# A change to a kernel

A Trainium2 kernel in Tile for eight cores. Each change is traced through the code before it is run; then its result is given, and at the end why.

## The inputs

From the reference program:

~~~python
kernel_name = 'mk_conv_preact_d2_conv_nhwc768_r2_c73782'
~~~

The reference program's inputs, by name, type and shape, before any split over the cores:

~~~text
x: bfloat16 [2, 48, 48, 384]
L0_conv_registers: bfloat16 [16, 384]
L0_conv_qkv_w: bfloat16 [1152, 384]
L0_conv_qkv_b: bfloat16 [1152]
L0_conv_out_w: bfloat16 [384, 384]
L0_conv_out_b: bfloat16 [384]
L1_conv_qkv_w: bfloat16 [1152, 384]
L1_conv_qkv_b: bfloat16 [1152]
L1_conv_proj_w: bfloat16 [384, 384]
L1_conv_proj_b: bfloat16 [384]
L1_conv_rel_pos_h: bfloat16 [63, 32]
L1_conv_rel_pos_w: bfloat16 [63, 32]
~~~

## The kernel

This version passes the check below. Parts that the changes do not touch are left out, as marked.

~~~python
import contextlib
import numpy as np
import ml_dtypes
from concourse import bass, mybir
BF = mybir.dt.bfloat16
F32 = mybir.dt.float32
I32 = mybir.dt.int32
ALU = mybir.AluOpType
AF = mybir.ActivationFunctionType
AX = mybir.AxisListType
C = 384
NH = 12
TOK = 576
NTOK = 2304
BR, BC = 4, 16
NBLK = 9
NK = 236
KT = 118
SCALE = float(1.0 / np.sqrt(32.0))
def input_shard_spec():
    return {}
def _onehot_np():
    pat = np.zeros((2, 64, 18, 16, 8), np.float32)
    for tt in range(18):
        e = (tt % 6) % 2
        for i in range(15):
            pat[:, 32 + i, tt, i, :] = 1.0
        for jj in range(8):
            pat[:, 47 + 8 * e + jj, tt, :, jj] = 1.0
        pat[:, 63, tt] = 1.0
    return pat.reshape(128, NTOK).astype(ml_dtypes.bfloat16)
def _select_np():
    sel = np.zeros((128, 4, 9, 64), np.float32)
    for j in range(4):
        a_, b_, d = [32 * ((j + n) % 4) for n in (1, 2, 3)]
        def add(k, base, hi, col, val):
            if k < 47:
                sel[(base + k) if k < 32 else (d + hi + k - 32), j, g, col] += val
        for g in range(9):
            a, bp = g // 3, g % 3
            for c in range(32):
                sel[32 * j + c, j, g, c] = 1.0
            for i in range(15):
                add(16 * a + i, a_, 2, 32 + i, 1.0)
                add(16 * a + 15, a_, 2, 32 + i, -1.0)
            for jj in range(16):
                add(16 * bp + jj, b_, 17, 47 + jj, 1.0)
                add(16 * a + 15, a_, 2, 47 + jj, 1.0)
            sel[d, j, g, 63] = 1.0
    return sel.reshape(128, 4 * 9 * 64).astype(ml_dtypes.bfloat16)
def _blocks():
    out = []
    for rb in range(3):
        for cb in range(3):
            out.append((4 * rb, 16 * cb, 4 * rb, min(max(16 * cb - 3, 0), 26)))
    return out
def _mask_np():
    m = np.zeros((4, KT, NBLK, 2, 64), np.float32)
    for c in range(4):
        for bi, (qr, qc, kr, kc) in enumerate(_blocks()):
            q = np.arange(64)
            qh, qw = 12 * c + qr + q // 16, qc + q % 16
# ... lines 63 to 72 left out
def _group_np():
    ch = np.arange(C).reshape(3, 128).T
    g = (ch[:, :, None] // 12 == np.arange(32)).astype(np.float32)
    gt = np.zeros((128, C), np.float32)
    gt[:32] = np.arange(C)[None, :] // 12 == np.arange(32)[:, None]
    bm = (np.arange(128)[:, None] // 32 == np.arange(4)).astype(np.float32)
    return np.ascontiguousarray(np.concatenate([g.reshape(128, 96) / 12.0, gt, bm], 1))
def _blockones_np():
    p = np.arange(128) // 32
    same = p[:, None] == p[None, :]
    turned = (p[:, None] + 3) % 4 == p[None, :]
    return np.concatenate([np.eye(128), same, turned], 1).astype(ml_dtypes.bfloat16)
CUT = 64
HEADROOM = 70.0
TINY = 1e-35
LOST = 1e-30
PAIRS = [(0, 1), (2, 3), (4, 5), (6, 7), (8, 9), (10, 11)]
TT1 = [(0, 128), (128, 128), (256, 128), (384, 64), (448, 128)]
ALLC = [list(range(8))]
def kernel(tc, ins, outs):
    nc = tc.nc
    consts = {
        "onehot": nc.inline_tensor(_onehot_np(), name="c_onehot"),
        "select": nc.inline_tensor(_select_np(), name="c_select"),
        "mask": nc.inline_tensor(_mask_np(), name="c_mask"),
        "group": nc.inline_tensor(_group_np(), name="c_group"),
        "ident": nc.inline_tensor(_blockones_np(), name="c_ident"),
    }
    pid = nc.partition_id()
    with tc.sbuf_pool(name="flags", bufs=1) as fp:
        bad = fp.tile([1, 1], I32, name="bad")
        _forward(tc, ins, outs, consts, pid, bad, False)
        flag = nc.values_load(bad[:], min_val=0, max_val=128)
        with tc.If(flag > 0):
            _forward(tc, ins, outs, consts, pid, None, True)
def _forward(tc, ins, outs, consts, pid, bad, slow):
# ... lines 109 to 112 left out
    with contextlib.ExitStack() as st:
        E = mybir.EngineType
        per = st.enter_context(tc.sbuf_pool(name="per", bufs=1))
        l0 = contextlib.ExitStack()
        p0 = l0.enter_context(tc.sbuf_pool(name="p0", bufs=1))
        r0 = l0.enter_context(tc.sbuf_pool(name="r0", bufs=3))
        ps0 = l0.enter_context(tc.tile_pool(name="ps0", bufs=2, space=bass.MemoryType.PSUM))
        pools = {"p": ps0}
        def ps_s2():
            return ps0.tile([128, 1024], F32, name="T", tag="T")
        def ps_m():
            return pools["p"].tile([128, 512], F32, name="M", tag="M", bufs=4 if pools["p"] is ps0 else 2)
        idb = per.tile([128, 384], BF, name="idb")
        nc.sync.dma_start(out=idb[:], in_=consts["ident"][:, :])
        ident = idb[:, 0:128]
        bones = idb[:, 128:256]
        turned = idb[:, 256:384]
        every = [per.tile([128, 8, TOK], BF, name=f"every{i}") for i in range(3)]
        scr = [e[:].rearrange("p a c -> p (a c)") for e in every]
        kaug = [per.tile([128, NTOK], BF, name=f"kaug{h}") for h in range(6)]
        def stage(h):
            return kaug[h][:].rearrange("p (t c) -> p t c", t=6)
        xin = stage(1)[0:96]
        w0raw, w1raw = [stage(5), stage(4)], [stage(3), stage(2)]
        xh0 = p0.tile([72, 2, C], BF, name="xh0")
        xh1 = p0.tile([72, 2, C], BF, name="xh1")
        nc.sync.dma_start(
            out=xin, in_=xf[bass.ds(pid * TOK, TOK), :].rearrange("(t p) c -> p t c", p=96)
        )
        nc.sync.dma_start(
            out=xh0[:],
            in_=xf[bass.ds(((pid + 7) & 7) * TOK + 432, 144), :].rearrange("(t p) c -> p t c", p=72),
        )
        nc.sync.dma_start(
# ... lines 147 to 149 left out
        def load_raw(eng, qkv, out, raw):
            src = ins[qkv][:, :].rearrange("(t p) c -> p t c", p=128)
            eng.dma_start(out=raw[0][:, 0:3, :], in_=src[:, 0:3, :])
            eng.dma_start(out=raw[0][:, 3:6, :], in_=src[:, 3:6, :])
            eng.dma_start(out=raw[1][:, 0:3, :], in_=src[:, 6:9, :])
            eng.dma_start(out=raw[1][:, 3:6, :], in_=ins[out][:, :].rearrange("(t p) c -> p t c", p=128))
        load_raw(nc.sync, "L0_conv_qkv_w", "L0_conv_out_w", w0raw)
        gall = per.tile([128, 484], F32, name="gall")
        nc.sync.dma_start(out=gall[:], in_=consts["group"][:, :])
        regs = p0.tile([16, C], BF, name="regs")
        nc.sync.dma_start(out=regs[:], in_=ins["L0_conv_registers"][:, :])
        braw = p0.tile([24, 128], BF, name="braw")
# ... lines 162 to 166 left out
        mask = p0.tile([KT, NBLK, 128], BF, name="mask")
# ... lines 168 to 170 left out
        rph = p0.tile([63, 2, 4, 32], BF, name="rph")
# ... lines 172 to 174 left out
        ab = per.tile([128, 60, 128], BF, name="ab")
        ones = per.tile([1, 128], BF, name="ones")
        onesf = p0.tile([128, 128], F32, name="onesf")
        v0 = p0.tile([KT, 2 * NBLK, NH, 33], BF, name="v0")
        vs = p0.tile([128, 7, NH, 33], BF, name="vs")
        dv = l0.enter_context(tc.tile_pool(name="dv", bufs=1, space=bass.MemoryType.DRAM))
        vd = [dv.tile([n, NH * 33], BF, name=f"vd{i}") for i, n in enumerate((480, 672))]
# ... lines 182 to 185 left out
        xraw = p0.tile([128, 3, 864], BF, name="xraw")
# ... lines 187 to 202 left out
        def pack_stats(bs, pool, tag, ncol):
            mv = pool.tile([128, 3, 2], F32, name="mv" + tag)
            pay = pool.tile([128, ncol], F32, name="pay" + tag)
            p3 = pay[:, 0:6].rearrange("p (a b) -> p a b", b=2)
            for kt in range(3):
                nc.vector.bn_aggr(mv[:, kt, :], bs[:, kt, :, :].rearrange("p a b -> p (a b)"))
            nc.vector.tensor_tensor(p3[:, :, 1], mv[:, :, 0], mv[:, :, 0], ALU.mult)
            nc.vector.tensor_copy(p3[:, :, 0], mv[:, :, 0])
            nc.vector.tensor_tensor(p3[:, :, 1], p3[:, :, 1], mv[:, :, 1], ALU.add)
            return pay
        half = per.tile([128, 2], F32, name="half")
        nc.gpsimd.memset(half[:], 0.5)
        def root(v):
            nc.gpsimd.tensor_tensor(v, v, half[:, 0 : v.shape[1]], ALU.pow)
        eps_t = {}
        for e in (1e-5, 1e-30):
            eps_t[e] = per.tile([128, 1], F32, name=f"eps{len(eps_t)}")
            nc.vector.memset(eps_t[e][:], e)
        def busy0(n):
            m = ps_m()
            for _ in range(n):
                nc.tensor.matmul(m[:], ident, w0[:, 0, 0:512], start=True, stop=True)
        def group_norm(allst, pool, tag, eps, times_r, busy=None, mid=None):
            tot = pool.tile([128, 6], F32, name="tot" + tag)
            nc.vector.tensor_reduce(
                tot[:], allst[:, bass.ds(pid & 4, 4), 0:6].rearrange("p r f -> p f r"), AX.X, ALU.add
            )
            g = ps_m()
            for kt in range(3):
                nc.tensor.matmul(
                    g[0:32, 0:2], gall[:, 32 * kt : 32 * kt + 32], tot[:, 2 * kt : 2 * kt + 2],
                    start=kt == 0, stop=kt == 2,
                )
            if mid:
                mid(0)
            g32 = pool.tile([32, 2], F32, name="g32" + tag)
            nc.vector.tensor_scalar(g32[:], g[0:32, 0:2], 0.25, None, ALU.mult)
            m, e2 = g32[:, 0:1], g32[:, 1:2]
            v = pool.tile([32, 2], F32, name="var" + tag)
            nc.vector.scalar_tensor_tensor(v[:, 0:1], m, m, e2, ALU.mult, ALU.subtract)
            nc.vector.tensor_scalar(v[:, 0:1], v[:, 0:1], 0.0, None, ALU.min)
            nc.scalar.activation(v[:, 0:1], v[:, 0:1], AF.Sqrt, scale=-1.0, bias=eps_t[eps][0:32, :])
            if mid:
                mid(1)
            nc.vector.reciprocal(g32[:, 1:2], v[:, 0:1])
            if times_r:
                nc.vector.scalar_tensor_tensor(g32[:, 0:1], m, -1.0, g32[:, 1:2], ALU.mult, ALU.mult)
            else:
                nc.vector.tensor_scalar(g32[:, 0:1], m, -1.0, None, ALU.mult)
            hl = pool.tile([32, 2, 2], BF, name="hl" + tag)
            nc.vector.tensor_copy(hl[:, 0, :], g32[:])
            nc.vector.tensor_tensor(hl[:, 1, :], g32[:], hl[:, 0, :], ALU.subtract)
            if busy:
                busy(3)
            for ot in range(3):
                nc.tensor.matmul(
                    g[:, 8 + 4 * ot : 12 + 4 * ot], gtb[:, 128 * ot : 128 * ot + 128],
                    hl[:].rearrange("p a b -> p (a b)"), start=True, stop=True,
                )
            gs = pool.tile([128, 3, 2], F32, name="gs" + tag)
            g4 = g[:, 8:20].rearrange("p (a b c) -> p a b c", a=3, b=2)
            nc.vector.tensor_copy(gs[:], g4[:, :, 0, :])
            nc.vector.tensor_tensor(gs[:], gs[:], g4[:, :, 1, :], ALU.add)
            return gs[:, :, 1], gs[:, :, 0]
        gtb = per.tile([32, C], BF, name="gtb")
        nc.gpsimd.tensor_copy(gtb[:], gall[0:32, 96:480])
        tab = per.tile([128, 1], F32, name="tab")
        nc.scalar.activation(tab[:], eps_t[1e-5][:], AF.Sqrt)
        st0 = per.tile([128, 8, 6], F32, name="st0")
        st1 = per.tile([128, 8, 7], F32, name="st1")
        bs0 = p0.tile([128, 3, 2, 6], F32, name="bs0")
# ... lines 274 to 297 left out
        w0 = p0.tile([128, 3, 1536], BF, name="w0")
        load_wt(w0raw, w0, [nc.scalar.copy] * 3, (0, 1))
        bias = per.tile([128, 24], F32, name="bias")
        bcol = per.tile([128, 24], BF, name="bcol")
# ... lines 302 to 306 left out
        xn = p0.tile([128, 3, 880], BF, name="xn")
# ... lines 308 to 312 left out
        def bias_row(w, bv, bo, name):
# ... lines 314 to 322 left out
            row = per.tile([1, C], BF, name=name)
# ... lines 324 to 335 left out
        kall = p0.tile([128, 3, 880], BF, name="kall")
        qall = p0.tile([128, 3, TOK], BF, name="qall")
        amx = p0.tile([128, 2, 3], F32, name="amx")
        def gather(dst, src, bi, eng):
            _, _, kr, kc = blocks[bi]
            d = dst[:].rearrange("p k (t x) -> p k t x", t=2)
            for kt in range(3):
                s = src[:, kt, 0:864].rearrange("p (r c) -> p r c", c=48)[:, kr : kr + 10, kc : kc + 22]
                eng.tensor_copy(
                    d[:, kt, :, 0:110].rearrange("p t (r c) -> p t r c", c=22),
                    s.rearrange("p (t r) c -> p t r c", t=2),
                )
            eng.tensor_copy(d[:, :, :, 110:118], src[:, :, 864:880].rearrange("p k (t x) -> p k t x", t=2))
# ... lines 349 to 367 left out
        def v_load(bi):
            _, _, kr, kc = blocks[bi]
            for t in range(2):
                d = vd[min(kr, 1)][0:1]
                tok = (kr + 5 * t - 4 * min(kr, 1)) * 48 + kc
                src = bass.AP(d.tensor, d.offset + tok * 396, [[48 * 396, 5], [396, 22], [1, 396]])
                nc.sync.dma_start(out=v0[0:110, 2 * bi + t].rearrange("p h e -> p (h e)"), in_=src)
        for hg in range(3):
# ... lines 376 to 378 left out
            if hg == 1:
                vr = p0.tile([16, NH, 33], BF, name="vr")
# ... lines 381 to 430 left out
        prod = p0.tile([128, 3, 4], F32, name="prod")
# ... lines 432 to 440 left out
        shift0 = p0.tile([128, 1], F32, name="shift0")
        nc.vector.tensor_reduce(shift0[:], m[:, 0:12], AX.X, ALU.min)
        nc.vector.tensor_scalar(shift0[:], shift0[:], HEADROOM, None, ALU.add)
        min0 = per.tile([128, 5], F32, name="min0")
        nc.vector.memset(min0[:], 1.0)
        xk = per.tile([128, 3, 18, 128], BF, name="xk")
        x1 = per.tile([128, 3, TOK + 2], BF, name="x1")
        xsend = p0.tile([128, 3, TOK], BF, name="xsend")
        kblks = {}
        for bi in range(NBLK):
            kblks[bi] = r0.tile([128, 3, NK], BF, name="kblk", tag="kblk", bufs=NBLK)
# ... lines 452 to 456 left out
        def load_onehot(h):
            g = gate[0]
            nc.vector.tensor_copy(kaug[h][0:1, 0:1], g[0:1, 0, 0:1])
            nc.sync.dma_start(out=kaug[h][:], in_=consts["onehot"][:, :])
        sel = per.tile([128, 4, 9, 64], BF, name="sel")
        def load_sel():
            nc.vector.tensor_copy(sel[0:1, 0, 0, 0:1], gate[0][0:1, 0, 0:1])
            nc.sync.dma_start(out=sel[:], in_=consts["select"][:, :].rearrange("p (a b c) -> p a b c", a=4, b=9))
        def q_of(j, hg, bi):
            qr, qc, _, _ = blocks[bi]
            q = qall[32 * j : 32 * j + 32, hg, :].rearrange("p (r c) -> p r c", c=48)
            return q[:, qr : qr + 4, qc : qc + 16]
        def l0_scores(bi, kblk):
            ps = []
            for jj in range(2):
# ... lines 472 to 484 left out
                p = r0.tile([KT, 2, 384], BF, name="p0t", tag="p0t", bufs=6)
# ... lines 486 to 488 left out
        def l0_mask(bi, p):
            pv = p[:].rearrange("p a (h b) -> p (a h) b", b=128)
            nc.vector.tensor_tensor(pv, pv, mask[:, bi, :].unsqueeze(1).to_broadcast([KT, 6, 128]), ALU.mult)
        def l0_scores_slow(bi, kblk):
# ... lines 493 to 496 left out
            neg = r0.tile([64, NK], F32, name="negs", bufs=1)
# ... lines 498 to 502 left out
            ps = [r0.tile([KT, 2, 384], BF, name="p0t", tag="p0t", bufs=6) for _ in range(2)]
            for hg in range(3):
                for j in range(4):
                    qc = r0.tile([128, 64], BF, name="qcs", bufs=2)
                    P = slice(32 * j, 32 * j + 32)
# ... lines 508 to 510 left out
                    sm = r0.tile([64, NK], F32, name="sms", bufs=2)
                    nc.vector.tensor_tensor(sm[:], m[0:64, 0:NK], neg[:], ALU.add)
                    mx = r0.tile([64, 1], F32, name="mxs", bufs=2)
                    nc.vector.tensor_reduce(mx[:], sm[:], AX.X, ALU.max)
                    nc.vector.tensor_scalar(sm[:], sm[:], mx[:], None, ALU.subtract)
                    e = r0.tile([64, NK], BF, name="es", bufs=2)
# ... lines 517 to 523 left out
        def l0_pv(o, b2, bi, ps):
            for h in range(NH):
                hg, j = h // 4, h % 4
                for t in range(2):
                    nc.tensor.matmul(
                        o[64 * b2 : 64 * b2 + 64, 33 * h : 33 * h + 33],
                        ps[j // 2][:, j % 2, (hg * 2 + t) * 64 : (hg * 2 + t + 1) * 64],
                        v0[:, 2 * bi + t, h, :],
                        start=t == 0,
                        stop=t == 1,
                    )
        def l0_norm(o, ip, n):
            ov = o[:n, 0 : 33 * NH].rearrange("p (h e) -> p h e", e=33)
            rc = r0.tile([128, NH], F32, name="rc0")
# ... lines 538 to 541 left out
            on = r0.tile([128, C], BF, name="on0")
# ... lines 543 to 549 left out
        def l0_turn(n, on):
            m = ps_m()
            mb = m[:].bitcast(BF)
            for kt in range(3):
                nc.tensor.transpose(mb[:, kt * 128 : kt * 128 + n], on[:n, kt * 128 : kt * 128 + 128], ident[:n, :n])
            return mb
        def l0_ot(n, mb, copy):
            ot_ = r0.tile([128, 3, 128], BF, name="oT0")
            copy(ot_[:, :, 0:n], mb[:, 0:384].rearrange("p (a b) -> p a b", a=3)[:, :, 0:n])
            return ot_
        def l0_proj(n, ot_):
            m = ps_m()
            for ot in range(3):
                for kt in range(3):
                    nc.tensor.matmul(
                        m[:, ot * 128 : ot * 128 + n],
                        w0[:, kt, 1152 + ot * 128 : 1280 + ot * 128],
                        ot_[:, kt, 0:n],
                        start=kt == 0,
                        stop=kt == 2,
                    )
            return m
        def l0_add(bis, m):
            for b2, bi in enumerate(bis):
                qr, qc, _, _ = blocks[bi]
                def blk(ap):
                    return ap.rearrange("p k (r c) -> p k r c", c=48)[:, :, qr : qr + 4, qc : qc + 16]
                a = m[:, 0:384].rearrange("p (k n) -> p k n", k=3)[:, :, 64 * b2 : 64 * b2 + 64]
                nc.vector.tensor_tensor(
                    blk(x1[:, :, 0:TOK]), a.rearrange("p k (r c) -> p k r c", c=16), blk(xraw[:, :, 144:720]), ALU.add
                )
        w1 = per.tile([128, 3, 1536], BF, name="w1")
        ext = per.tile([128, 2, 96], BF, name="ext")
        rev = per.tile([128, 2, 64], BF, name="rev")
        exh = per.tile([128, 60], BF, name="exh")
        relb = per.tile([128, 2], F32, name="relb")
        def l1_consts_a():
            load_wt(w1raw, w1, [nc.scalar.copy, nc.vector.tensor_copy, nc.scalar.copy])
            load_onehot(2)
            load_onehot(3)
# ... lines 590 to 604 left out
        def l1_consts_b():
            rq = p0.tile([128, 2, 64], BF, name="rq")
            nc.vector.tensor_tensor(rq[:, :, 0:63], rev[:, :, 0:63], rev[:, :, 0:63], ALU.mult)
            m = ps_m()
            for n in range(2):
                nc.tensor.matmul(m[:, 64 * n : 64 * n + 63], bones, rq[:, n, 0:63], start=True, stop=True)
            nc.vector.tensor_reduce(
                relb[:], m[:, 0:128].rearrange("p (a b) -> p a b", a=2)[:, :, 0:63], AX.X, ALU.max
            )
            nc.vector.tensor_scalar(relb[:], relb[:], 4.0, 1e-30, ALU.mult, ALU.max)
            root(relb[:])
            nc.gpsimd.tensor_tensor(relb[:, 0:1], relb[:, 0:1], relb[:, 1:2], ALU.add)
        def l1_consts_ab(j):
            P = slice(32 * j, 32 * j + 32)
            a, b, d = [32 * ((j + n) % 4) for n in (1, 2, 3)]
            def win(s, n, off, w):
                return bass.AP(s.tensor, s.offset + off, [list(s.ap[0]), [1, n], [1, w]])
            def last(s, n, w):
                return bass.AP(s.tensor, s.offset + 47, [list(s.ap[0]), [1, n], [0, w]])
# ... lines 624 to 637 left out
        obc = p0.tile([128, 3], F32, name="obc")
# ... lines 639 to 645 left out
        with tc.collective(replica_groups=ALLC, shared_outs=[st1[:]] + [e[:] for e in every], sems=4) as cc:
            incs = []
            def send_rows(i):
                t = slice(192 * i, 192 * i + 192)
                for kt in range(3):
                    nc.scalar.copy(
                        xsend[:, i, 192 * kt : 192 * kt + 192].rearrange("p (b v j) -> p v b j", v=4, j=8),
                        x1[:, kt, t].rearrange("p (v b j) -> p v b j", v=4, j=8),
                    )
                incs.append(
                    cc.remote_dma_broadcast_einops(
                        every[i][:], xsend[:, i, :], remote_sem=cc.sems[i], repeat="R p f -> S p R f"
                    )
                )
            bs1 = per.tile([128, 3, 3, 6], F32, name="bs1")
            def stats_rows(i):
                for kt in range(3):
                    nc.vector.bn_stats(bs1[:, kt, i, :], x1[:, kt, 192 * i : 192 * i + 192])
# ... lines 664 to 709 left out
            pay1 = pack_stats(bs1, per, "1", 7)
            nc.vector.tensor_reduce(pay1[:, 6:7], min0[:], AX.X, ALU.min)
            inc1 = cc.remote_dma_broadcast_einops(
                st1[:], pay1[:], remote_sem=cc.sems[3], repeat="R p f -> S p R f"
# ... lines 714 to 721 left out
        l0.close()
        p1 = st.enter_context(tc.sbuf_pool(name="p1", bufs=1))
        r1 = st.enter_context(tc.sbuf_pool(name="r1", bufs=2))
        pools["p"] = st.enter_context(tc.tile_pool(name="pp", bufs=1, space=bass.MemoryType.PSUM))
        def ps_s():
            return pools["p"].tile([128, 1024], F32, name="S", tag="S", bufs=2)
        def ps_o():
            return pools["p"].tile([128, 512], F32, name="O", tag="O", bufs=2)
        v1 = p1.tile([128, 18, 6, 96], BF, name="v1")
        hr = p1.tile([128, 1], F32, name="hr")
        nc.gpsimd.memset(hr[:], HEADROOM)
        def tile_piece(R, i, copy):
            u = 3 * R + i
            copy(
                xk[:, :, 6 * (u // 4) : 6 * (u // 4) + 6, 32 * (u % 4) : 32 * (u % 4) + 32],
                every[i][:, bass.ds((pid & 4) + R, 1), :].rearrange("p a (k b w) -> p (a k) b w", k=3, w=32),
            )
        for R in range(4):
            tile_piece(R, 0, nc.vector.tensor_copy)
        pieces = [lambda R=R: tile_piece(R, 1, nc.vector.tensor_copy) for R in range(4)]
        bq = per.tile([128, 3], F32, name="bq")
        nc.vector.tensor_scalar(bq[:], bias[:, 12:15], SCALE, None, ALU.mult)
        wps = ps_s()[:, 0:512]
        def keep_busy(n):
            for _ in range(n):
                nc.tensor.matmul(wps, ident, ab[:, 0:4, :], start=True, stop=True)
        rt = p1.tile([128, 5, C], BF, name="rt")
        s4 = ps_s()
        rps = [ps_o()[:, 0:C], s4[:, 0:C], ps_o()[:, 0:C], ps_m()[:, 0:C], s4[:, 512 : 512 + C]]
        def rows_mm(k):
            pieces.pop(0)()
            if k:
                return
            for t in (1, 4, 0, 2, 3):
                c0, w = TT1[t]
                for kt in range(3):
                    nc.tensor.matmul(
                        rps[t][:w, kt * 128 : kt * 128 + 128], x1[:, kt, c0 : c0 + w], ident[:],
                        start=kt == 0, stop=kt == 2,
                    )
        def rows_out(ts):
            for t in ts:
                w = TT1[t][1]
                nc.scalar.copy(rt[:w, t, :], rps[t][:w])
        def rows_a(_):
            pieces.pop(0)()
            keep_busy(1)
            nc.scalar.copy(rt[:, 1:5:3, :], s4[:].rearrange("p (a b) -> p a b", a=2)[:, :, 0:C])
            rows_out((0,))
        rs, nm = group_norm(st1, per, "1", 1e-5, False, rows_a, rows_mm)
        keep_busy(2)
        qcol, kcol, vcol = slice(0, C), slice(C, 2 * C), slice(2 * C, 3 * C)
        for kt in range(3):
            nc.vector.tensor_scalar(w1[:, kt, qcol], w1[:, kt, qcol], rs[:, kt : kt + 1], SCALE, ALU.mult, ALU.mult)
            nc.scalar.activation(w1[:, kt, kcol], w1[:, kt, kcol], AF.Identity, scale=rs[:, kt : kt + 1])
        rows_out((2, 3))
        nc.gpsimd.tensor_copy(x1[:, :, TOK], nm)
        nc.gpsimd.tensor_tensor(x1[:, :, TOK + 1], nm, x1[:, :, TOK], ALU.subtract)
        for kt in range(3):
            nc.gpsimd.tensor_scalar(w1[:, kt, vcol], w1[:, kt, vcol], rs[:, kt : kt + 1], None, ALU.mult)
# ... lines 782 to 786 left out
        qT = p1.tile([128, 3, TOK], BF, name="qT")
        qn = p1.tile([128, 3, TOK], BF, name="qn")
        qsq = p1.tile([128, 3, TOK], BF, name="qsq")
        bqs = p1.tile([128, 3], F32, name="bqs")
        def halves(s):
            return s[:].rearrange("p (a b) -> p a b", a=2)[:, :, 0:288]
        def q_proj(hg):
            s = ps_s()
            for hh in (1, 0):
                w = 288 + 2 * hh
                for kt in range(3):
                    nc.tensor.matmul(
                        s[:, hh * 512 : hh * 512 + w],
                        w1[:, kt, hg * 128 : hg * 128 + 128],
                        x1[:, kt, hh * 288 : hh * 288 + w],
                        start=kt == 0,
                        stop=kt == 2,
                    )
            nc.vector.tensor_scalar(bqs[:, hg : hg + 1], s[:, 800:801], bq[:, hg : hg + 1], s[:, 801:802], ALU.add, ALU.add)
            out = qT[:, hg, :].rearrange("p (a b) -> p a b", a=2)
            if hg == 1:
                nc.vector.tensor_scalar(out, halves(s), bqs[:, hg : hg + 1], None, ALU.add)
            else:
                nc.scalar.activation(out, halves(s), AF.Identity, bias=bqs[:, hg : hg + 1])
        qaug = p1.tile([128, NH, TOK], BF, name="qaug")
        km = p1.tile([128, 3, 6], F32, name="km")
        def q_norm(hg):
            sq, out = qsq[:, hg, :], qn[:, hg, :]
            s = ps_s()
            for hh in range(2):
                nc.tensor.matmul(
                    s[:, hh * 512 : hh * 512 + 288], turned, sq[:, hh * 288 : hh * 288 + 288], start=True, stop=True
                )
            nc.scalar.activation(
                out.rearrange("p (a b) -> p a b", a=2), halves(s), AF.Sqrt, bias=eps_t[1e-30][:]
            )
        def k_mm(hg, tt, n, ps):
            for t0 in range(0, n, 4):
                w = min(4, n - t0)
                for kt in range(3):
                    nc.tensor.matmul(
                        ps[:, t0 * 128 : (t0 + w) * 128],
                        w1[:, kt, C + hg * 128 : C + hg * 128 + 128],
                        xk[:, kt, tt + t0 : tt + t0 + w, :],
                        start=kt == 0,
                        stop=kt == 2,
                    )
        def k_max(hg, i, sq, ps):
            w = sq.shape[1]
            for b0 in range(0, w, 512):
                b1 = min(w, b0 + 512)
                nc.tensor.matmul(ps[:, b0:b1], turned, sq[:, b0:b1], start=True, stop=True)
            nc.vector.tensor_reduce(km[:, hg, i : i + 1], ps[:, 0:w], AX.X, ALU.max)
        def k_shift(hg, n):
            v = p1.tile([128, 1], F32, name=f"v2{hg}")
            nc.vector.tensor_reduce(v[:], km[:, hg, 0:n], AX.X, ALU.max)
            nc.vector.tensor_scalar(v[:], v[:], 1e-30, None, ALU.max)
            root(v[:])
            return v
        def k_shift2(hg, v, js=(0, 1, 2, 3)):
            eng = nc.vector
            if 0 in js:
                eng.tensor_scalar(v[:], v[:], relb[:, 0:1], -1.02, ALU.add, ALU.mult)
            for j in js:
                d = 32 * ((j + 3) % 4)
                out, x = qaug[d : d + 1, 4 * hg + j, :], qn[d : d + 1, hg, :]
                eng.tensor_scalar(out, x, v[d : d + 1, :], HEADROOM, ALU.mult, ALU.add)
        def k_dma(hg):
            for j in range(4):
                d = 64 * (j % 2)
                nc.sync.dma_start(out=kaug[2 * hg + j // 2][d : d + 32, :], in_=kst[hg][32 * j : 32 * j + 32, :])
        def v_group(hg, t0, n, ps):
            for i in range(n):
                tt = t0 + i
                for kt in range(3):
                    nc.tensor.matmul(
                        ps[:, i * 128 : i * 128 + 128],
                        xk[:, kt, tt, :],
                        w1[:, kt, 768 + hg * 128 : 896 + hg * 128],
                        start=kt == 0,
                        stop=kt == 2,
                    )
            pv = ps[:, 0 : n * 128].rearrange("p (t b e) -> p t b e", b=4, e=32)
            def evac():
                for pr in range(2):
                    vd = v1[:, t0 : t0 + n, 2 * hg + pr, :].rearrange("p t (b e) -> p t b e", e=32)[:, :, 0:3:2, :]
                    nc.vector.tensor_copy(vd, pv[:, :, 2 * pr : 2 * pr + 2, :])
            return evac
        def rel_quarter(cq, spread=True):
            if spread:
                banks = [f()[:, 0:432] for f in (ps_m, ps_m, ps_o, ps_o)]
            else:
                banks = [t[:, o : o + 432] for t in (ps_s(), ps_s()) for o in (0, 512)]
            o4 = [b.rearrange("p (k r c) -> p k r c", k=3, r=12) for b in banks]
# ... lines 881 to 898 left out
            for j in (1, 3):
                nc.scalar.copy(outs_[j], o4[j])
            def rest(js=(0, 2)):
                for j in js:
                    nc.vector.tensor_copy(outs_[j], o4[j])
            return rest
        qA = {}
        qB = p1.tile([128, 6, 9, 128], BF, name="qB")
        def sel_mm(out, pr, g, c0, c1):
            for s_ in range(2):
                h = 2 * pr + s_
                nc.tensor.matmul(
                    out[64 * s_ : 64 * s_ + 64, :], sel[:, h % 4, g, :], qaug[:, h, c0:c1], start=True, stop=True
                )
        def q_first(v_evac):
            qA[0] = r1.tile([128, 9, 448], BF, name="qA", tag="qA", bufs=2)
            for g in range(4):
                ps = ps_m() if g % 2 else ps_o()
                sel_mm(ps[:, 0:448], 0, g, 0, 448)
                if g == 1:
                    v_evac()
                (nc.vector.tensor_copy if g % 2 else nc.scalar.copy)(qA[0][:, g, :], ps[:, 0:448])
        def v_job(hg, t0):
            v_group(hg, t0, min(4, 18 - t0), ps_m())()
        def q_jobs(pr):
            def job(g):
                if g == 0 and pr:
                    qA[pr] = r1.tile([128, 9, 448], BF, name="qA", tag="qA", bufs=2)
                ps = ps_m()
                sel_mm(ps[:, 0:448], pr, g, 0, 448)
                nc.vector.tensor_copy(qA[pr][:, g, :], ps[:, 0:448])
            return [(max(0, 18 * (pr - 1)), lambda g=g: job(g)) for g in range(9)]
        def q_late(pr):
            def job(g0):
                ps = ps_m()
                for k in range(3):
                    sel_mm(ps[:, 128 * k : 128 * k + 128], pr, g0 + k, 448, 576)
                nc.vector.tensor_copy(qB[:, pr, g0 : g0 + 3, :], ps[:, 0:384].rearrange("p (a b) -> p a b", a=3))
            return [(0, lambda g0=g0: job(g0)) for g0 in (0, 3, 6)]
        CH = ((0, 1024), (1024, 2048), (2048, 2304))
        for hg in range(3):
            q_proj(hg)
# ... lines 941 to 943 left out
        def k_first(a):
            ps = ps_s()
            k_mm(0, 6 * a, 6, ps)
            ksl = kst[0][:, 768 * a : 768 * a + 768]
            sq = r1.tile([128, 1024], BF, name="p1t", tag="p1t", bufs=6)
            nc.vector.tensor_copy(ksl, ps[:, 0:768])
            if a == 1:
                nc.gpsimd.tensor_tensor(sq[:, 0:768], ksl, ksl, ALU.mult)
            else:
                nc.scalar.activation(sq[:, 0:768], ps[:, 0:768], AF.Square)
            sqs.append(sq)
        for hg in range(3):
            eng = nc.gpsimd if hg else nc.vector
            eng.tensor_tensor(qsq[:, hg, :], qT[:, hg, :], qT[:, hg, :], ALU.mult)
        k_first(0)
        rel_quarter(1)()
# ... lines 960 to 968 left out
        dummy = p1.tile([128, 1], F32, name="dummy")
# ... lines 970 to 980 left out
        def bias_o():
            m = ps_m()
            for hg in range(3):
                for kt in range(3):
                    nc.tensor.matmul(
                        m[:, 2 * hg : 2 * hg + 2], w1[:, kt, 768 + 128 * hg : 896 + 128 * hg], x1[:, kt, TOK : TOK + 2],
                        start=kt == 0, stop=kt == 2,
                    )
            for hg in range(3):
                nc.vector.tensor_scalar(
                    bcol[:, 18 + hg : 19 + hg], m[:, 2 * hg : 2 * hg + 1], bias[:, 18 + hg : 19 + hg],
                    m[:, 2 * hg + 1 : 2 * hg + 2], ALU.add, ALU.add,
                )
        ob = {}
        def bias_o2():
            ob["1"] = bias_row(w1, 18, 21, "ob1")
        def background(hg):
            spans = [(512 * i, min(NTOK, 512 * i + 512)) for i in range(5)]
            def sqk(i):
                c0, c1 = spans[i]
                return qsq[:].rearrange("p a b -> p (a b)")[:, 512 * (i % 3) : 512 * (i % 3) + c1 - c0]
            def s_job(i):
                ksl = kst[hg][:, slice(*spans[i])]
                nc.gpsimd.tensor_tensor(sqk(i), ksl, ksl, ALU.mult)
            def k_job(i):
                c0, c1 = spans[i]
                ps = ps_m()
                k_mm(hg, c0 // 128, (c1 - c0) // 128, ps)
                nc.vector.tensor_copy(kst[hg][:, c0:c1], ps[:, 0 : c1 - c0])
                if i:
                    s_job(i - 1)
            def n_job(i):
                if i == 2:
                    s_job(4)
                    k_dma(hg)
                k_max(hg, i, sqk(i), ps_m())
            K, N, V = [
# ... lines 1018 to 1028 left out
        def bias_rows():
            m = ps_m()
            nc.tensor.matmul(m[:, 0:C], ones[:, 0:128], ob["1"][:], start=True, stop=True)
            obb = p1.tile([128, C], F32, name="obb")
            nc.vector.tensor_copy(obb[:], m[:, 0:C])
            for t, (_, w) in enumerate(TT1):
                nc.gpsimd.tensor_tensor(rt[:w, t, :], rt[:w, t, :], obb[:w, :], ALU.add)
        def vw(tt, h):
            return v1[:, tt, h // 2, 32 * (h % 2) : 32 * (h % 2) + 64]
        minA = p1.tile([128, 6], F32, name="minA")
        minB = p1.tile([128, 6], F32, name="minB")
        dp = st.enter_context(tc.tile_pool(name="dp", bufs=2, space=bass.MemoryType.DRAM))
        rcB = p1.tile([128, 128], F32, name="rcB")
        nc.vector.memset(rcB[:], 1.0)
        flg = p1.tile([128, 2], F32, name="flg")
        flall = p1.tile([128, 16], F32, name="flall")
        xkf = xk[:].rearrange("p k r t -> p (k r t)")
        yv = [e[:, 0 : 8 * C] for e in scr] + [xkf[:, 0 : 8 * C], xkf[:, 8 * C : 16 * C]]
        yv = [v.rearrange("p (r c) -> p r c", r=8) for v in yv]
        def qs(pr, s_, tt, q0, c0, c1):
            g = (tt // 6) * 3 + (tt % 6) // 2
            P = slice(64 * s_, 64 * s_ + 64)
            return qA[pr][P, g, c0:c1] if q0 == 0 else qB[P, pr, g, c0:c1]
        def ks(pr, s_, tt):
            return kaug[pr][64 * s_ : 64 * s_ + 64, tt * 128 : tt * 128 + 128]
        def heads_fast(q0, n, done, waiting):
            LAG = 2
# ... lines 1056 to 1077 left out
            for it, (ip, tts) in enumerate(tiles):
# ... lines 1079 to 1089 left out
                p = r1.tile([128, 1024], BF, name="p1t", tag="p1t", bufs=6)
# ... lines 1091 to 1095 left out
                ps[it] = p
                waiting.append(lambda it=it: pv(it))
                tick[0] += 1
                catch_up()
                if len(waiting) >= LAG + 2:
                    if todo:
                        todo.pop(0)()
                    if sel_q and it >= sel_q[0][0]:
                        sel_q.pop(0)[1]()
                    if len(waiting) > LAG:
                        waiting.pop(0)()
                        waiting.pop(0)()
                elif q0 == 0 and it in (1, 2):
                    todo.pop(0)()
        def heads_slow(q0, n, done, waiting):
            for ip in range(6):
                while todo and ip == 0:
                    todo.pop(0)()
                while sel_q and sel_q[0][0] <= 18 * ip + 14:
                    sel_q.pop(0)[1]()
                o = ps_o()
                for s_ in range(2):
                    for t0 in range(0, n, 128):
                        slow_head(q0, t0, min(128, n - t0), ip, s_, o)
                done(ip, o)
                catch_up(True)
        def slow_head(q0, t0, w, ip, s_, o):
            def scores(c0, c1):
                s = ps_s()
                for tt in range(c0 // 128, c1 // 128):
                    nc.tensor.matmul(
                        s[:w, tt * 128 - c0 : tt * 128 - c0 + 128], qs(ip, s_, tt, q0, t0, t0 + w), ks(ip, s_, tt),
                        start=True, stop=True,
                    )
                return s
            mx = r1.tile([128, 3], F32, name="mxl")
            for i, (c0, c1) in enumerate(CH):
                s = scores(c0, c1)
                nc.vector.tensor_reduce(mx[:w, i : i + 1], s[:w, 0 : c1 - c0], AX.X, ALU.max)
            nm = r1.tile([128, 1], F32, name="nml")
            nc.vector.tensor_reduce(nm[:w, :], mx[:w, :], AX.X, ALU.max, negate=True)
            for i, (c0, c1) in enumerate(CH):
                s = scores(c0, c1)
                e = r1.tile([128, 1024], BF, name="p1t", tag="p1t", bufs=6)
                nc.scalar.activation(e[:w, 0 : c1 - c0], s[:w, 0 : c1 - c0], AF.Exp, bias=nm[:w, :])
                for u in range(0, (c1 - c0) // 128, 2):
# ... lines 1142 to 1147 left out
                    pt = r1.tile([128, 2, 128], BF, name="ptl", bufs=1)
                    nc.vector.tensor_copy(pt[:, :, 0:w], mb[:, 0:256].rearrange("p (a b) -> p a b", a=2)[:, :, 0:w])
                    for v in range(2):
                        tt = c0 // 128 + u + v
                        nc.tensor.matmul(
                            o[64 * s_ : 64 * s_ + 64, t0 : t0 + w], vw(tt, 2 * ip + s_), pt[:, v, 0:w],
                            start=tt == 0, stop=tt == 17,
                        )
        late, tick = [], [0]
        def later(delay, fn):
            late.append((tick[0] + delay, fn))
            late.sort(key=lambda e: e[0])
        def catch_up(all_=False):
            while late and (all_ or late[0][0] <= tick[0]):
                late.pop(0)[1]()
        def attend(q0, n, waiting):
            oT = r1.tile([128, 3, n], BF, name=f"oT{n}", bufs=1)
            def put(ip, src, rc):
                for s_, ob in ((0, 0), (1, 96)):
                    h = 2 * ip + s_
                    eng = nc.gpsimd if big and ip < 5 else nc.vector
                    eng.tensor_tensor(
                        oT[32 * (h % 4) : 32 * (h % 4) + 32, h // 4, 0:n],
                        src[ob : ob + 32, 0:n], rc[ob : ob + 32, 0:n], ALU.mult,
                    )
            def done_small(ip, o):
                for ob, sb in ((0, 32), (96, 64)):
                    nc.vector.tensor_scalar(
                        rcB[ob : ob + 32, 0:n], o[sb : sb + 32, 0:n], TINY, 3e38, ALU.max, ALU.min,
                        accum_out=minB[ob : ob + 32, ip : ip + 1],
                    )
                nc.vector.reciprocal(rcB[:, 0:n], rcB[:, 0:n])
                put(ip, o, rcB)
            def done_big(ip, o):
                osb = r1.tile([128, 448], F32, name="osb")
                nc.vector.tensor_scalar(
                    osb[:], o[:, 0:448], 0.0, 3e38, ALU.add, ALU.min, accum_out=minA[:, ip : ip + 1]
                )
                d1 = dp.tile([2, 448], F32, name="d1")
                d2 = dp.tile([2, 448], F32, name="d2")
                sm = r1.tile([112, 8], F32, name="sm")
                rc = r1.tile([128, 448], F32, name="rc", bufs=1)
                for s_ in range(2):
                    nc.sync.dma_start(out=d1[s_ : s_ + 1, :], in_=osb[32 + 32 * s_ : 33 + 32 * s_, :])
                nc.sync.dma_start(out=sm[:], in_=d1[:].rearrange("s (p f) -> (s p) f", f=8))
                later(5 if ip == 5 else 7, lambda: recip(sm, d2, rc))
                later(11 if ip == 5 else 15, lambda: put(ip, osb, rc))
            def recip(sm, d2, rc):
                nc.vector.tensor_scalar(sm[:], sm[:], TINY, None, ALU.max)
                nc.vector.reciprocal(sm[:], sm[:])
                nc.sync.dma_start(out=d2[:].rearrange("s (p f) -> (s p) f", f=8), in_=sm[:])
                for s_, ob in ((0, 0), (1, 96)):
                    nc.sync.dma_start(out=rc[ob : ob + 32, :], in_=d2[s_ : s_ + 1, :].to_broadcast([32, 448]))
            big = n == 448
            done = done_big if big else done_small
            (heads_slow if slow else heads_fast)(q0, n, done, waiting)
            return oT
        def finish(q0, n, yall, oT):
            y = (qn if n == 448 else qsq)[:].rearrange("p a b -> p (a b)")[:, 0 : 4 * C]
            y = y.rearrange("p (t c) -> p t c", t=4)
            tts = [(t, min(128, n - t * 128)) for t in range((n + 127) // 128)]
            last = bad is not None and q0 + n == TOK
            parts = [(t, a, min(w, a + CUT)) for t, w in tts for a in range(0, w, CUT)] if q0 else [(t, 0, w) for t, w in tts]
            dsts = [yall[t][a:b] for t, a, b in parts]
            block = tc.collective(
                replica_groups=ALLC, shared_outs=dsts + [flall[:]] * last, sems=len(parts) + last
            )
            cc, incs = [], [None] * (len(parts) + 1)
            def send(i, dst, src, repeat):
                incs[i] = cc[0].remote_dma_broadcast_einops(dst, src, remote_sem=cc[0].sems[i], repeat=repeat)
            def piece(t, w):
                m = ps_m()
                for kt in range(3):
                    nc.tensor.matmul(
                        m[:w, 0:C], oT[:, kt, t * 128 : t * 128 + w], w1[:, kt, 1152:1536], start=kt == 0, stop=kt == 2
                    )
                if not cc:
                    cc.append(block.__enter__())
                if last:
                    flags()
                nc.vector.tensor_tensor(y[:w, t, :], m[:w, 0:C], rt[:w, 4 if q0 else t, :], ALU.add)
                for i, (t_, a, b) in enumerate(parts):
                    if t_ == t:
                        send(i, dsts[i], y[a:b, t, :], "R p f -> S p R f")
            def flags():
                for P in (slice(0, 32), slice(96, 128)):
                    nc.vector.tensor_reduce(flg[P, 1:2], minB[P, :], AX.X, ALU.min)
                send(len(parts), flall[:], flg[:], "R p f -> S p (R f)")
            def store():
                if last:
                    cc[0].wait_inc(cc[0].sems[-1], incs[len(parts)], acquire=[flall[:]])
                    nc.vector.tensor_reduce(flg[:, 0:1], flall[:], AX.X, ALU.min)
                    fb = p1.tile([128, 2], BF, name="fb")
                    nc.vector.memset(fb[:, 1:2], 1.0)
                    nc.vector.tensor_scalar(fb[:, 0:1], flg[:, 0:1], LOST, None, ALU.is_lt)
                    m = ps_m()
                    nc.tensor.matmul(m[0:1, 0:1], fb[:, 0:1], fb[:, 1:2], start=True, stop=True)
                    nc.vector.tensor_copy(bad[:], m[0:1, 0:1])
                for i, (t, a, b) in enumerate(parts):
                    cc[0].wait_inc(cc[0].sems[i], incs[i], acquire=[dsts[i]])
                    c0 = q0 + t * 128
                    dst = of.rearrange("(r t) c -> t r c", r=8)[c0 + a : c0 + b]
                    nc.sync.dma_start(out=dst, in_=dsts[i])
                block.__exit__(None, None, None)
            return [lambda t=t, w=w: piece(t, w) for t, w in tts] + [store]
        def flags_a():
            if bad is not None:
                nc.vector.memset(flg[:], 1.0)
                for P in (slice(32, 64), slice(64, 96)):
                    nc.vector.tensor_reduce(flg[P, 0:1], minA[P, :], AX.X, ALU.min)
                nc.vector.tensor_tensor(flg[:, 0:1], flg[:, 0:1], pay1[:, 6:7], ALU.min)
        waiting = []
        oA = attend(0, 448, waiting)
        for i, f in enumerate(finish(0, 448, yv[0:4], oA)):
            later(16 + 2 * min(i, 3), f)
        later(23, flags_a)
        oB = attend(448, 128, waiting)
        for f in waiting:
            f()
        catch_up(True)
        for f in finish(448, 128, yv[4:5], oB):
            f()
~~~

## The check

Each version is built for the chip and then run in the instruction-level simulator with its race detector on. The run must end, and the outputs must be finite and agree with the reference within bounds. A version can fail by a data race, a semaphore race, a deadlock, NaN or inf, wrong values, a read of memory that it has not written, or a refusal by the build. The simulator fills memory that was never written with NaN and refuses most reads of bytes that still belong to an earlier tile. Tile gives a tile its slot at its first write; tiles of one tag take their slots in the order in which the code first writes them, while other ready work may be reordered; a deadlock over slots is found when the kernel is built.

## Change 1, to the kernel above

~~~diff
--- before.py
+++ after.py
@@ -87,7 +87,8 @@
 TINY = 1e-35
 LOST = 1e-30
 PAIRS = [(0, 1), (2, 3), (4, 5), (6, 7), (8, 9), (10, 11)]
-TT1 = [(0, 128), (128, 128), (256, 128), (384, 64), (448, 128)]
+NA, NB = 512, 64
+TT1 = [(0, 128), (128, 128), (256, 128), (384, 128), (512, 64)]
 ALLC = [list(range(8))]
 def kernel(tc, ins, outs):
     nc = tc.nc
@@ -747,12 +748,12 @@
                 nc.tensor.matmul(wps, ident, ab[:, 0:4, :], start=True, stop=True)
         rt = p1.tile([128, 5, C], BF, name="rt")
         s4 = ps_s()
-        rps = [ps_o()[:, 0:C], s4[:, 0:C], ps_o()[:, 0:C], ps_m()[:, 0:C], s4[:, 512 : 512 + C]]
+        rps = [ps_o()[:, 0:C], s4[:, 0:C], ps_o()[:, 0:C], s4[:, 512 : 512 + C], ps_m()[:, 0:C]]
         def rows_mm(k):
             pieces.pop(0)()
             if k:
                 return
-            for t in (1, 4, 0, 2, 3):
+            for t in (1, 3, 0, 2, 4):
                 c0, w = TT1[t]
                 for kt in range(3):
                     nc.tensor.matmul(
@@ -766,7 +767,7 @@
         def rows_a(_):
             pieces.pop(0)()
             keep_busy(1)
-            nc.scalar.copy(rt[:, 1:5:3, :], s4[:].rearrange("p (a b) -> p a b", a=2)[:, :, 0:C])
+            nc.scalar.copy(rt[:, 1:5:2, :], s4[:].rearrange("p (a b) -> p a b", a=2)[:, :, 0:C])
             rows_out((0,))
         rs, nm = group_norm(st1, per, "1", 1e-5, False, rows_a, rows_mm)
         keep_busy(2)
@@ -774,7 +775,7 @@
         for kt in range(3):
             nc.vector.tensor_scalar(w1[:, kt, qcol], w1[:, kt, qcol], rs[:, kt : kt + 1], SCALE, ALU.mult, ALU.mult)
             nc.scalar.activation(w1[:, kt, kcol], w1[:, kt, kcol], AF.Identity, scale=rs[:, kt : kt + 1])
-        rows_out((2, 3))
+        rows_out((2, 4))
         nc.gpsimd.tensor_copy(x1[:, :, TOK], nm)
         nc.gpsimd.tensor_tensor(x1[:, :, TOK + 1], nm, x1[:, :, TOK], ALU.subtract)
         for kt in range(3):
@@ -903,7 +904,7 @@
                     nc.vector.tensor_copy(outs_[j], o4[j])
             return rest
         qA = {}
-        qB = p1.tile([128, 6, 9, 128], BF, name="qB")
+        qB = p1.tile([128, 6, 9, NB], BF, name="qB")
         def sel_mm(out, pr, g, c0, c1):
             for s_ in range(2):
                 h = 2 * pr + s_
@@ -911,30 +912,32 @@
                     out[64 * s_ : 64 * s_ + 64, :], sel[:, h % 4, g, :], qaug[:, h, c0:c1], start=True, stop=True
                 )
         def q_first(v_evac):
-            qA[0] = r1.tile([128, 9, 448], BF, name="qA", tag="qA", bufs=2)
+            qA[0] = r1.tile([128, 9, NA], BF, name="qA", tag="qA", bufs=2)
             for g in range(4):
                 ps = ps_m() if g % 2 else ps_o()
-                sel_mm(ps[:, 0:448], 0, g, 0, 448)
+                sel_mm(ps[:, 0:NA], 0, g, 0, NA)
                 if g == 1:
                     v_evac()
-                (nc.vector.tensor_copy if g % 2 else nc.scalar.copy)(qA[0][:, g, :], ps[:, 0:448])
+                (nc.vector.tensor_copy if g % 2 else nc.scalar.copy)(qA[0][:, g, :], ps[:, 0:NA])
         def v_job(hg, t0):
             v_group(hg, t0, min(4, 18 - t0), ps_m())()
         def q_jobs(pr):
             def job(g):
                 if g == 0 and pr:
-                    qA[pr] = r1.tile([128, 9, 448], BF, name="qA", tag="qA", bufs=2)
+                    qA[pr] = r1.tile([128, 9, NA], BF, name="qA", tag="qA", bufs=2)
                 ps = ps_m()
-                sel_mm(ps[:, 0:448], pr, g, 0, 448)
-                nc.vector.tensor_copy(qA[pr][:, g, :], ps[:, 0:448])
+                sel_mm(ps[:, 0:NA], pr, g, 0, NA)
+                nc.vector.tensor_copy(qA[pr][:, g, :], ps[:, 0:NA])
             return [(max(0, 18 * (pr - 1)), lambda g=g: job(g)) for g in range(9)]
         def q_late(pr):
-            def job(g0):
+            def job(g0, g1):
                 ps = ps_m()
-                for k in range(3):
-                    sel_mm(ps[:, 128 * k : 128 * k + 128], pr, g0 + k, 448, 576)
-                nc.vector.tensor_copy(qB[:, pr, g0 : g0 + 3, :], ps[:, 0:384].rearrange("p (a b) -> p a b", a=3))
-            return [(0, lambda g0=g0: job(g0)) for g0 in (0, 3, 6)]
+                for g in range(g0, g1):
+                    sel_mm(ps[:, NB * (g - g0) : NB * (g - g0 + 1)], pr, g, NA, TOK)
+                nc.vector.tensor_copy(
+                    qB[:, pr, g0:g1, :], ps[:, 0 : NB * (g1 - g0)].rearrange("p (a b) -> p a b", b=NB)
+                )
+            return [(0, lambda g=g: job(*g)) for g in ((0, 5), (5, 9))]
         CH = ((0, 1024), (1024, 2048), (2048, 2304))
         for hg in range(3):
             q_proj(hg)
@@ -1179,31 +1182,31 @@
                 nc.vector.reciprocal(rcB[:, 0:n], rcB[:, 0:n])
                 put(ip, o, rcB)
             def done_big(ip, o):
-                osb = r1.tile([128, 448], F32, name="osb")
+                osb = r1.tile([128, NA], F32, name="osb")
                 nc.vector.tensor_scalar(
-                    osb[:], o[:, 0:448], 0.0, 3e38, ALU.add, ALU.min, accum_out=minA[:, ip : ip + 1]
-                )
-                d1 = dp.tile([2, 448], F32, name="d1")
-                d2 = dp.tile([2, 448], F32, name="d2")
-                sm = r1.tile([112, 8], F32, name="sm")
-                rc = r1.tile([128, 448], F32, name="rc", bufs=1)
+                    osb[:], o[:, 0:NA], 0.0, 3e38, ALU.add, ALU.min, accum_out=minA[:, ip : ip + 1]
+                )
+                d1 = dp.tile([2, NA], F32, name="d1")
+                d2 = dp.tile([2, NA], F32, name="d2")
+                sm = r1.tile([128, 8], F32, name="sm")
+                rc = r1.tile([128, NA], F32, name="rc", bufs=1)
                 for s_ in range(2):
                     nc.sync.dma_start(out=d1[s_ : s_ + 1, :], in_=osb[32 + 32 * s_ : 33 + 32 * s_, :])
                 nc.sync.dma_start(out=sm[:], in_=d1[:].rearrange("s (p f) -> (s p) f", f=8))
-                later(5 if ip == 5 else 7, lambda: recip(sm, d2, rc))
-                later(11 if ip == 5 else 15, lambda: put(ip, osb, rc))
+                later(3 if ip == 5 else 7, lambda: recip(sm, d2, rc))
+                later(6 if ip == 5 else 15, lambda: put(ip, osb, rc))
             def recip(sm, d2, rc):
                 nc.vector.tensor_scalar(sm[:], sm[:], TINY, None, ALU.max)
                 nc.vector.reciprocal(sm[:], sm[:])
                 nc.sync.dma_start(out=d2[:].rearrange("s (p f) -> (s p) f", f=8), in_=sm[:])
                 for s_, ob in ((0, 0), (1, 96)):
-                    nc.sync.dma_start(out=rc[ob : ob + 32, :], in_=d2[s_ : s_ + 1, :].to_broadcast([32, 448]))
-            big = n == 448
+                    nc.sync.dma_start(out=rc[ob : ob + 32, :], in_=d2[s_ : s_ + 1, :].to_broadcast([32, NA]))
+            big = n == NA
             done = done_big if big else done_small
             (heads_slow if slow else heads_fast)(q0, n, done, waiting)
             return oT
         def finish(q0, n, yall, oT):
-            y = (qn if n == 448 else qsq)[:].rearrange("p a b -> p (a b)")[:, 0 : 4 * C]
+            y = (qn if n == NA else qsq)[:].rearrange("p a b -> p (a b)")[:, 0 : 4 * C]
             y = y.rearrange("p (t c) -> p t c", t=4)
             tts = [(t, min(128, n - t * 128)) for t in range((n + 127) // 128)]
             last = bad is not None and q0 + n == TOK
@@ -1257,13 +1260,13 @@
                     nc.vector.tensor_reduce(flg[P, 0:1], minA[P, :], AX.X, ALU.min)
                 nc.vector.tensor_tensor(flg[:, 0:1], flg[:, 0:1], pay1[:, 6:7], ALU.min)
         waiting = []
-        oA = attend(0, 448, waiting)
-        for i, f in enumerate(finish(0, 448, yv[0:4], oA)):
-            later(16 + 2 * min(i, 3), f)
-        later(23, flags_a)
-        oB = attend(448, 128, waiting)
+        oA = attend(0, NA, waiting)
+        for i, f in enumerate(finish(0, NA, yv[0:4], oA)):
+            later(9 + 2 * min(i, 3), f)
+        later(16, flags_a)
+        oB = attend(NA, NB, waiting)
         for f in waiting:
             f()
         catch_up(True)
-        for f in finish(448, 128, yv[4:5], oB):
+        for f in finish(NA, NB, yv[4:5], oB):
             f()
~~~

### Trace

1. Hunks in order.
 - Constants: `NA, NB = 512, 64`; `TT1[3]` becomes (384, 128) and `TT1[4]` becomes (512, 64).
 - `rps`: entry 3 moves to the second half of `s4` (tag S), entry 4 to `ps_m()` (tag M). Matmul order is (1, 3, 0, 2, 4).
 - `rows_a` copies into `rt[:, 1:5:2, :]`; later `rows_out((2, 4))`.
 - `qB` shrinks to 64 columns; `qA` grows to 512.
 - `q_late` has two jobs per pair, (0,5) and (5,9), where it had three.
 - `done_big`: `osb`, `d1`, `d2`, `rc` are 512 wide, `sm` has 128 rows; ip 5 delays fall from 5/11 to 3/6.
 - `finish`: the test is `n == NA`. Tail: delays 9, 11, 13, 15, 15 and 16; second pass is (512, 64).

2. Row tiles. Do the strided copy and the row indices agree? `rt[:, 1:5:2, :]` is indices 1 and 3. `s4` viewed with a=2 gives columns 0..383 and 512..895, which are `rps[1]` and `rps[3]`. Both have w=128, so all 128 partitions of both banks are written before the copy. `rows_out((0,))` and `rows_out((2, 4))` cover the rest; for t=4, w=64 and only `[:64]` is written and read. x1 columns end at 512+64=576. In `finish`, `rt[:w, 4 if q0 else t, :]` takes rows 0..3 with w=128 and row 4 with w=64. `bias_rows` walks the same `TT1`. These agree.

3. First-write order of tag M. `group_norm` writes `g` before `mid(0)` runs `rows_mm`; inside it the M tile is again the last one written (t=4, formerly t=3). Two M tiles are live against bufs=2, as the code asks. S holds `wps` and `s4`, bufs=2; O holds two. No third tile of a tag is added. `s4`'s halves lie in different 2 KiB banks, so each group's `start` clears only its own bank, as the Trainium skill's PSUM page describes zero regions.

4. 512-column products. `sel_mm(ps[:, 0:NA], ...)` writes 512 fp32 = 2048 bytes, exactly one bank, which is the limit per matmul. `qaug[:, h, 0:512]` is inside 576. `qA[pr][:, g, :]` is [128,512], matching the copy. O tiles are [128,512], so `o[:, 0:NA]` is in bounds. The `s` and `p1t` tiles are 1024 wide, so two heads of 512 fit. The score and PV lines of `heads_fast` are left out; whether they compute offsets from n cannot be read.

5. `q_late`. Job (0,5): g=0..4 at 64g, the last ending at 320; the copy views 320 as 5×64 into `qB[:, pr, 0:5, :]`. Job (5,9): 4×64=256 into g 5..8. All nine g are filled, from `qaug` columns 512..576. `qs` reads `qB[P, pr, g, c0:c1]` with c up to 64. Every byte has a writer, provided that the jobs are popped before use.

6. Are they popped in time? At most one `sel_q` job goes per trip that finds `len(waiting) >= 4`. In pass A, with one token tile per trip, there are 108 trips and pops fall on odd trips. The making of `sel_q` and part of the loop are left out. If pass B packs 1024/(2·64)=8 token tiles, it has 3 trips per pair, 18 in all, where 128 columns gave 5 per pair. A pair now needs two jobs (4 trips) per 3 trips; before it needed three jobs (6 trips) per 5. The backlog grows by one trip per pair in both. Assuming 50 `q_jobs` first, 3 late jobs fall in A's last trips. Pair 5's jobs then land at B trips 15 and 17, against need at 15 and 16; formerly 25, 27, 29 against need at 25, 26, 28. Both are late by the same job, so any lead of one job in the unseen lines that served the old numbers serves the new. The assumption must be off somewhere, since the old version works; nothing printed makes the new split worse. `heads_slow` drains `todo` at `ip == 0` and `sel_q` by threshold.

7. `done_big` shapes. `d1` is [2,512]; `"s (p f) -> (s p) f"` with f=8 gives 2·64=128 rows, equal to `sm` [128,8]. `d2` is the same. `rc[ob:ob+32, :]` receives [32,512]. `put` reads rows 0..31 and 96..127 of `osb` and `rc`, all written. `oT` is named `oT512` and `oT64`, [128,3,n].

8. Does any `finish` piece get traced before the last `put`? Let T be the tick after pass A. `waiting` goes 1,2,3,4→2,3,4→2; trip 107 is odd, so two closures remain. In B, trip 0 makes three, trip 1 (tick T+2) makes four and pops both; the last PV and thus `done(5)` run at T+2. `later(3, ...)` gives `recip` at T+5 and `later(6, ...)` gives `put` at T+8. The first `piece` is at T+9. Margin one tick, formerly three (T+13 against T+16). `late` is sorted by tick, so `put` precedes. For ip 4, trip 89 is popped at trip 91, tick 92; `put` falls at 107, before T=108. `rc` has bufs=1: ip 5's write at T+5 comes after ip 4's read.

9. Remaining ticks. Pieces run at T+9, 11, 13, 15, then `store` at T+15 after piece 3, because the sort is stable and piece 3 was queued first. `flags_a` runs at T+16, after `minA`'s column 5. If B has fewer trips, `catch_up(True)` runs the rest in order before the second `finish`. In slow mode `catch_up(True)` follows each `done`, so `put` of ip 5 is traced before `finish` is queued.

10. Second `finish`: n=64, `tts=[(0,64)]`, `range(0, 64, 64)` gives one part (0,0,64). `sems=1+last`; `incs` has two entries; the flags use index 1 and `sems[-1]` is the same semaphore 1. `last` holds since 512+64=576. The first `finish` has four parts, four semaphores, and `yv[3]` now takes 128 rows. `yv[3]` is `xkf[:, 0:3072]`, with 128 partitions. `yv[4]` ends at 6144 of 6912. Does widening `yv[3]` meet a later reader of `xk`? Its readers are `k_mm` and `v_group`, needed for pass A's scores and PVs, and `bias_o` reads `x1`; pass B reads `kaug`, `v1`, `qB`. The collective is entered at the first piece, as before.

11. Output rows: q0+t·128 gives 0, 128, 256, 384 with 128 each, then 512 with 64: 576 rows, none twice. `y` for the big pass is `qn`, 1536 of 1728 columns; `n == NA` keeps the two passes in different buffers.

12. Small pass: `rcB[:, 0:64]` is inside 128 and was set to 1.0, so the reciprocal reads written data. `minB` rows 32..63 belong to no reduction: ob is 0 and 96, and flags read 0..31 and 96..127, which match.

13. Space per partition: `qB` −6912 bytes; `qA` +2304; `osb` +512; `rc` +256; the `oT` pair +384−384. It shrinks. PSUM is unchanged.

14. Weighing. No shape, index, semaphore count or slot order is found broken. The riskiest access is `piece`'s read of `oT` with the shortened delays, closed by `later(6 if ip == 5 else 15, ...)` landing at T+8 before `later(9 + 2 * min(i, 3), f)`. What remains is the left-out `heads_fast` layout for n=64 and the pacing of `q_late`. The forecast is a pass.

Verdict before the run: it passes the check (chance of passing: 83 in 100).

### Result

The version passed the check.

## Why change 1 passed

A near version read memory that it had not written, or went out of bounds:

~~~text
concourse.bass_interp.WorkerFailure: Worker process crashed during simulation: 1 (exit code 1), 2 (exit code 1), 3 (exit code 1), 4 (exit code 1), 5 (exit code 1), 6 (exit code 1), 7 (exit code 1), 8 (exit code 1)
Worker 1 raised RuntimeError: Attempt to read data for sbuf tensor oT512_1961 (id: 139) accessed memory that's partially uninitialized
(The other workers' errors are in this exception's `raised`, and on stderr.)
~~~

From that version to this one:

~~~diff
--- before.py
+++ after.py
@@ -1263,6 +1263,6 @@
         oA = attend(0, NA, waiting)
         for i, f in enumerate(finish(0, NA, yv[0:4], oA)):
-            later(8 + 2 * min(i, 3), f)
-        later(15, flags_a)
+            later(9 + 2 * min(i, 3), f)
+        later(16, flags_a)
         oB = attend(NA, NB, waiting)
         for f in waiting:
~~~

The tightest place is the order in which `piece` and the last `put` are traced. Pass A has 108 trips. With T the tick at its end, pair 5's last PV is popped in pass B's second trip, so `done_big(5, o)` runs at tick T+2. There `later(6 if ip == 5 else 15, lambda: put(ip, osb, rc))` books the last write of `oT` for T+8. `later(9 + 2 * min(i, 3), f)` books the first `piece` for T+9, so every 32-row block of `oT` has its writer in the program before `piece` takes it as a matmul operand.

The near version had `later(8 + 2 * min(i, 3), f)`, which also gives T+8. `late.sort(key=lambda e: e[0])` is stable, and the pieces are queued at T, before `put` is queued at T+2. In the tie `piece` comes first and reads `oT[:, kt, t * 128 : t * 128 + w]` with head 10's and head 11's rows unwritten. The message fits: `oT512_1961` is "partially uninitialized".

The rule comes from code and message together: Tile orders a read after writes already traced, and cannot make it wait for a write traced later; the simulator reports the unwritten bytes. `flags_a`, moved from 15 to 16, reads `minA`, complete at T+2 either way.

On a chip. No chip run of this version is shown, and a pass in the simulator leaves that open.

The trace in hindsight. Step 8 decided it: its T+8 for `put` against T+9 for the first `piece`, "Margin one tick", is confirmed by the near version, where removing that tick fails on `oT512_1961`. The stable sort used in step 9 explains why an equal tick is already too late. Steps 4, 6 and 14 rested on left-out lines of `heads_fast`; step 6 also assumed 50 `q_jobs` first and itself noted that this could not be exact. The pass settles, for the simulator, that `qB` is filled before pass B reads it and that the score layout holds for n=512 and n=64. The exact pop order stays unseen.

To carry over. When deferred jobs are re-timed by tick, work out the tick of the last writer and of the first reader, and in a tie check which was queued first, because a stable sort keeps queue order and a read traced before its write gets no dependency on it.
